# A change to a kernel

A Trainium2 kernel in raw Bass. Each change is traced through the code before it is run; then its result is given, and at the end why.

## The inputs

From the reference program:

~~~python
kernel_name = 'mk_gnn_resnorm_d4_gnn_r16_982e66'
~~~

The reference program's inputs, by name, type and shape:

~~~text
x: float32 [3125, 128]
src: int32 [103125]
dst: int32 [103125]
edge_type_3: int32 [103125]
L0_gnn_W: float32 [3, 128, 128]
L0_gnn_a_src: float32 [3, 128]
L0_gnn_a_dst: float32 [3, 128]
L0_gnn_b: float32 [3, 128]
L1_gnn_g_in: float32 [128]
L1_gnn_be_in: float32 [128]
L1_gnn_w1: float32 [128, 256]
L1_gnn_b1: float32 [256]
L1_gnn_g1: float32 [256]
L1_gnn_be1: float32 [256]
L1_gnn_w2: float32 [256, 128]
L1_gnn_b2: float32 [128]
L1_gnn_g2: float32 [128]
L1_gnn_be2: float32 [128]
L2_gnn_W: float32 [3, 128, 128]
L2_gnn_att_src: float32 [3, 4, 32]
L2_gnn_att_dst: float32 [3, 4, 32]
L2_gnn_bias: float32 [3, 128]
L2_gnn_rel_w: float32 [3]
L3_gnn_wq: float32 [128, 128]
L3_gnn_bq: float32 [128]
L3_gnn_wk: float32 [128, 128]
L3_gnn_bk: float32 [128]
L3_gnn_wv: float32 [128, 128]
L3_gnn_bv: float32 [128]
L3_gnn_wo: float32 [128, 128]
L3_gnn_bo: float32 [128]
L3_gnn_w1: float32 [128, 512]
L3_gnn_b1: float32 [512]
L3_gnn_w2: float32 [512, 128]
L3_gnn_b2: float32 [128]
L3_gnn_g1: float32 [128]
L3_gnn_be1: float32 [128]
L3_gnn_g2: float32 [128]
L3_gnn_be2: float32 [128]
~~~

## The kernel

This version passes the check below. Parts that the changes do not touch are left out, as marked.

~~~python
from contextlib import ExitStack
import concourse.bass as bass
from concourse import mybir
F32 = mybir.dt.float32
F16 = mybir.dt.float16
BF16 = mybir.dt.bfloat16
I32 = mybir.dt.int32
U32 = mybir.dt.uint32
ALU = mybir.AluOpType
ACT = mybir.ActivationFunctionType
AX = mybir.AxisListType
N = 3125
P = 125
NB = N // P
D = 128
PAD = 128
E = 103125
CH = P
NCH = E // CH
R = 3
DG = 5
NG = N // DG
GW = R * NB * DG
GE = GW + 1
SUB = 25
NSUB = E // SUB
ROW = CH // SUB
WIN = 2
NROWS = NSUB - ROW + 1
EPS = 1e-5
ROUND = 12582912.0
class Chain:
    def __init__(self, eng, sem, base=0):
        self.eng, self.sem, self.n, self.base = eng, sem, 0, base
    def __call__(self, ins):
        self.n += 1
        ins.then_inc(self.sem, 1)
        self.eng.wait_ge(self.sem, self.base + self.n)
def phase(body):
    def run(nc, K, *rest, **more):
        body(nc, K, nc.alloc_semaphore, *rest, **more)
    return run
def ready_first(eng, *values):
# ... lines 44 to 126 stand in the diff
                v.scalar_tensor_tensor(K.keys[:, :, 0], q[:], -float(P), fs, ALU.mult, ALU.add).then_inc(keys_ready, 1)
# ... lines 128 to 169 stand in the diff
                        for k in range(2):
                            n = 2 * w + k
                            pe.transpose(K.ps[0:P, j, n * P:(n + 1) * P], win[:, j, w, :, k],
                                         K.ident[0:P, 0:P]).then_inc(turned, 1)
@phase
def count_edges(nc, K, S):
    OHS = 5
    SLOTS = 25
    STEPS = NCH // SLOTS
# ... lines 179 to 181 left out
    with ExitStack() as ctx:
        sb = lambda name, shape, dt: ctx.enter_context(nc.sbuf_tensor(name, shape, dt))
        lo1 = sb("lo1", [P, P // DG, PAD, WIN], BF16)
# ... lines 185 to 188 left out
        (hot, counted, taken, summed, stored, cleared, diag, wide_hot, wide_used, moved) = (
            S("count_" + n) for n in ("hot", "counted", "taken", "summed", "stored", "cleared", "diag",
                                      "wide_hot", "wide_used", "moved"))
        with nc.Block() as block:
            @block.gpsimd
            def _(pool):
                pool.memset(stage[:], 0.0).then_inc(cleared, 1)
                pool.memset(total[:], 0.0).then_inc(cleared, 1)
                with pool.Fori(0, NB) as i:
                    pool.wait_ge(moved, 5 * i + 7)
                    for own in [stage[:, bass.ds(i % STAGES, 1), r, bass.ds(i, 1), 0:P] for r in range(R)] + \
                            [total[:, bass.ds(i % 2, 1), bass.ds(i, 1), 0:P]]:
                        own = own.rearrange("p a h d -> p (a h) d")
                        pool.tensor_tensor(own, own, K.ident16[0:P, 0:P].unsqueeze(1), ALU.add).then_inc(diag, 1)
            @block.vector
            def _(v):
                wide = v.value_load(K.wide[0:1, 0:1], min_val=0, max_val=1)
                with v.If(wide < 1):
                    with v.Fori(0, NB) as i:
                        for b in range(P // DG):
                            v.wait_ge(counted, i * (P // DG) + b + 1)
# ... lines 210 to 214 left out
                            for w in range(WIN):
                                ins = v.tensor_scalar(
                                    col1[:, b % OHS * WIN + w], K.iota_col[:],
                                    K.window_col[:, bass.ds(i * (P // DG) + b, 1), w], None, ALU.is_equal)
                            ins.then_inc(hot, 1)
                with v.Else():
                    with v.Fori(0, NG // OHS) as i:
                        for s in range(OHS):
                            with v.Fori(0, STEPS) as c:
                                v.wait_ge(wide_used, i * (OHS * STEPS) + s * STEPS + c + 1)
                                base = K.group_base[:, bass.ds(i * OHS + s, 1)]
                                for w in range(SLOTS):
                                    v.tensor_scalar(lo_wide[:, w], K.iota_col[:, 0:PAD],
                                                    K.keys[:, bass.ds(c * SLOTS + w, 1), 0], None, ALU.is_equal)
                                    ins = v.tensor_scalar(col1[:, w], K.iota_col[:], base,
# ... lines 230 to 233 left out
            def _(pe):
# ... lines 235 to 248 left out
                with pe.If(wide < 1):
                    with pe.Fori(0, NB) as i:
                        for b in range(P // DG):
# ... lines 252 to 254 left out
                            for w in range(WIN):
                                ins = pe.matmul(K.ps[0:P, s, 0:GW], lo1[:, b, 0:P, w], col1[:, s * WIN + w, 0:GW],
                                                start=(w == 0), stop=(w == WIN - 1))
                            ins.then_inc(counted, 1)
                            if b in ADDED:
                                add_up(i, ADDED.index(b), own=(b != ADDED[0]))
                with pe.Else():
                    pe.sem_inc(wide_used, 1)
                    def five_groups(i):
                        for s in range(OHS):
                            pe.wait_ge(taken, i * OHS + s + 1)
                            pe.matmul(K.ps[:, s, :], K.zeros[:, 0:128], K.zeros[:], start=True, stop=True)
                            with pe.Fori(0, STEPS) as c:
                                pe.wait_ge(wide_hot, i * (OHS * STEPS) + s * STEPS + c + 1)
                                for w in range(SLOTS):
                                    ins = pe.matmul(K.ps[0:P, s, 0:GW], lo_wide[:, w, 0:P], col1[:, w, 0:GW],
                                                    start=False, stop=False, skip_group_check=True)
                                ins.then_inc(wide_used, 1)
                            pe.matmul(K.ps[:, s, 0:128], K.zeros[:, 0:128], K.zeros[:, 0:128], start=False, stop=False,
                                      skip_group_check=True).then_inc(counted, 1)
# ... lines 275 to 282 left out
            def _(act):
                act.sem_inc(taken, OHS)
                act.wait_ge(cleared, 2)
                def move_total(i, n):
# ... lines 287 to 290 left out
                    for half, (h0, h1) in enumerate(HALVES):
                        ins = act.activation(total[:, bass.ds(slot, 1), h0:h1, 25 * q:25 * q + 25]
# ... lines 293 to 295 left out
                    ins.then_inc(moved, 1)
                with act.Fori(0, NB) as i:
                    act.wait_ge(stored, 64 * i + 64)
                    for b in range(P // DG):
                        act.wait_ge(counted, i * (P // DG) + b + 1 + OHS)
                        dst = stage[:, bass.ds(i % STAGES, 1), :, :, DG * b:DG * (b + 1)]
                        act.activation(dst.rearrange("p a r h d -> p (a r h) d"),
                                       K.ps[0:P, b % OHS, 0:GW].rearrange("p (x d) -> p x d", d=DG),
# ... lines 304 to 308 left out
            def _(sp):
                sp.sem_inc(stored, 64 * STAGES)
                with sp.Fori(0, NB) as i:
                    sp.wait_ge(diag, 4 * i + 4)
                    sp.wait_ge(stored, 64 * i + 64 * STAGES)
                    for r in range(R):
                        sp.dma_start(K.counts[r, :, bass.ds(i, 1)].rearrange("p a h d -> p (a h d)"),
                                     stage[:, bass.ds(i % STAGES, 1), r].rearrange("p a h d -> p (a h d)")).then_inc(stored, 16)
                    sp.dma_start(K.counts_all[:, bass.ds(i, 1)].rearrange("p a h d -> p (a h d)"),
# ... lines 318 to 378 stand in the diff
        @block.tensor
        def _(pe):
            for k in range(NB):
                pe.transpose(K.ps[:, k // 4, (k % 4) * P:(k % 4 + 1) * P], src[0:P, k, 0:D],
                             K.ident[0:P, 0:P]).then_inc(turned, 1)
        def move(eng, bank):
            eng.wait_ge(turned, min(4 * bank + 4, NB))
            w = min(4 * P, N - 4 * P * bank)
            out, got = dst[:, 4 * P * bank:4 * P * bank + w], K.ps[:, bank, 0:w]
            return out, got
        @block.vector
        def _(v):
            for bank in range(0, 7, 2):
                out, got = move(v, bank)
                v.tensor_copy(out, got)
        @block.scalar
        def _(act):
            for bank in range(1, 7, 2):
                out, got = move(act, bank)
                act.activation(out, got, ACT.Copy)
@phase
def turn_to_rows(nc, K, S, tag, src, dst, residual=None):
    turned = S(tag + "_turned")
    with nc.Block() as block:
        @block.tensor
        def _(pe):
            for k in range(NB):
                pe.transpose(K.ps[0:P, k // 4, (k % 4) * D:(k % 4 + 1) * D], src[:, k * P:(k + 1) * P],
                             K.ident[:]).then_inc(turned, 1)
        @block.vector
        def _(v):
            for bank in range(7):
                v.wait_ge(turned, min(4 * bank + 4, NB))
                n = min(4, NB - 4 * bank)
                out = dst[0:P, 4 * bank:4 * bank + n, 0:D]
                got = K.ps[0:P, bank, 0:n * D].rearrange("p (b f) -> p b f", f=D)
                if residual is None:
                    v.tensor_copy(out, got)
                else:
                    v.tensor_tensor(out, got, residual[0:P, 4 * bank:4 * bank + n, 0:D], ALU.add)
@phase
def batch_norm(nc, K, S, tag, z, out, g=None, b=None, relu=False, rows=None, bias=None):
    with ExitStack() as ctx:
        sb = lambda name, shape, dt: ctx.enter_context(nc.sbuf_tensor(tag + name, shape, dt))
# ... lines 423 to 425 left out
        own, rstd, turned, filled_v, filled_a = (S(tag + "_" + n) for n in
                                                 ("own", "rstd", "turned", "filledv", "filleda"))
        with nc.Block() as block:
            def bank(eng, m):
                eng.wait_ge(turned, min(4 * m + 4, NB))
# ... lines 431 to 434 left out
                def _(pe):
                    for k in range(NB):
                        pe.transpose(K.ps[:, k // 4, (k % 4) * P:(k % 4 + 1) * P], rows[0:P, k, 0:D],
                                     K.ident[0:P, 0:P]).then_inc(turned, 1)
# ... lines 439 to 465 left out
            def _(act):
                if rows is not None:
                    for m in range(1, 7, 2):
                        dst, got = bank(act, m)
                        act.activation(dst, got, ACT.Identity, bias=0.0 if bias is None else bias).then_inc(filled_a, 1)
                act.wait_ge(own, 3)
                act.activation(mv[:, 1:2], mv[:, 1:2], ACT.Sqrt).then_inc(rstd, 1)
                act.wait_ge(own, 5 + (g is not None) + (b is not None))
                act.activation(out[:, 1700:N], z[:, 1700:N], ACT.Relu if relu else ACT.Identity,
                               bias=sc[:, 1:2], scale=sc[:, 0:1])
# ... lines 476 to 479 left out
        sb = lambda name, shape, dt: ctx.enter_context(nc.sbuf_tensor(tag + name, shape, dt))
# ... lines 481 to 483 left out
        own, rstd = S(tag + "_own"), S(tag + "_rstd")
# ... lines 485 to 501 left out
            def _(act):
                act.wait_ge(own, 3)
                act.activation(mv[:, :, 1], mv[:, :, 1], ACT.Sqrt).then_inc(rstd, 1)
                act.wait_ge(own, 5)
                for k in range(BY_ACT):
                    act.activation(x[:, k], x[:, k], ACT.Identity, bias=shift[:, k:k + 1], scale=mv[:, k, 1:2])
@phase
def scores(nc, K, S, tag, k, counts, H, F, T):
    FH = D // H
    with ExitStack() as ctx:
        sb = lambda name, shape, dt: ctx.enter_context(nc.sbuf_tensor(tag + name, shape, dt))
# ... lines 513 to 522 left out
        (proj, projv, adp, adt, adz, adst, own, mx, mxr, asr, ur, tr, part, rest, vals_ready) = (
            S(tag + "_" + n) for n in ("proj", "projv", "adp", "adt", "adz", "adst", "own", "mx", "mxr", "asr",
                                       "ur", "tr", "part", "rest", "vals"))
        W = D + 2 * H
# ... lines 527 to 564 left out
            def _(pool):
                pool.memset(adr[:], 0.0).then_inc(adz, 1)
                pool.wait_ge(mx, 2)
                pool.partition_all_reduce(gmax[:, 1], gmax[:, 0], P, bass.bass_isa.ReduceOp.max).then_inc(mxr, 1)
            @block.sync
            def _(sp):
                for c in range(5):
                    sp.dma_start(T.ct[:, c], counts[:, 0:5, 5 * c:5 * c + 5]).then_inc(T.landed[c], 16)
                sp.wait_ge(adt, 7)
                sp.dma_start(K.ad_rows[0:H], adr[:]).then_inc(adst, 16)
                sp.wait_ge(adst, 16)
                sp.sem_inc(T.ad_landed, 16)
                sp.dma_start(T.ad[:, 0].rearrange("p h d -> p (h d)"),
                             K.ad_rows[0:H, 0:5].rearrange("h b d -> h (b d)").partition_broadcast(P)
                             ).then_inc(T.ad_landed, 16)
# ... lines 580 to 626 left out
def attention_one(nc, K, S, tag, counts, F, T, degree=False):
    AHEAD = 3
    with ExitStack() as ctx:
        sb = lambda name, shape, dt: ctx.enter_context(nc.sbuf_tensor(tag + name, shape, dt))
# ... lines 631 to 729 left out
def attention_heads(nc, K, S, tag, counts, H, F, T):
    AHEAD = 3
    HF = H * F
    by_act = lambda s: list(range(2 if s % 8 == 7 else 1, H))
    masks = [sum(len(by_act(i)) for i in range(s)) for s in range(NB + 1)]
    with ExitStack() as ctx:
        sb = lambda name, shape, dt: ctx.enter_context(nc.sbuf_tensor(tag + name, shape, dt))
# ... lines 737 to 742 left out
        with nc.Block() as block:
# ... lines 744 to 814 left out
            def _(pe):
                pe.sem_inc(used, 25)
                with pe.Fori(0, 5) as g:
                    for s in range(NB):
# ... lines 819 to 822 left out
                        for b in range(5):
# ... lines 824 to 832 left out
                            for p in range(2):
                                ins = pe.matmul(K.ps[:, b, 0:2 * HF].rearrange("p (h a f) -> p h a f", h=H, a=2)[:, :, 1],
# ... lines 835 to 837 left out
                            if s == NB - 1 and b < 4:
                                ins.then_inc(full, 1)
                        ins.then_inc(used, 1)
@phase
def gat_normalise(nc, K, S, tag, num, top, z, degree):
    with ExitStack() as ctx:
        rden = ctx.enter_context(nc.sbuf_tensor(tag + "rden", [P, NB], F32))
        own, root = S(tag + "_own"), S(tag + "_root")
        with nc.Block() as block:
# ... lines 847 to 859 left out
            def _(act):
                if degree:
                    act.wait_ge(own, 2)
                    act.activation(K.dinv[:], K.dinv[:], ACT.Sqrt).then_inc(root, 1)
@phase
def relation_sum(nc, K, S, tag, num, top, r):
    with ExitStack() as ctx:
        sb = lambda name, shape, dt: ctx.enter_context(nc.sbuf_tensor(tag + name, shape, dt))
        rden = sb("rden", [P, NB, 4], F32)
        own = S(tag + "_own")
        with nc.Block() as block:
            @block.vector
            def _(v):
                link = Chain(v, own)
                wr = K.relw[0:P, 3 + r:4 + r]
                link(v.reciprocal(rden[:], num[:, :, :, 32]))
                link(v.tensor_scalar(rden[:], rden[:], wr, top[:], ALU.mult, ALU.mult))
                link(v.tensor_tensor(num[:, :, :, 0:32], num[:, :, :, 0:32],
                                     rden[:].unsqueeze(3).to_broadcast([P, NB, 4, 32]), ALU.mult))
                x4 = K.x[:].rearrange("p b (h f) -> p b h f", h=4)
                link(v.tensor_tensor(x4, x4, num[:, :, :, 0:32], ALU.add))
                if r == 0:
                    bias = K.rows[0:P, 0:D]
                    link(v.tensor_scalar(bias, bias, wr, None, ALU.mult))
                    for i in range(1, R):
# ... lines 885 to 910 stand in the diff
        "ready", "part", "rest", "own", "greatest", "known", "scaling"))
    with ExitStack() as ctx:
        m = ctx.enter_context(nc.sbuf_tensor(tag + "m", [P, 2], F32))
        factor = ctx.enter_context(nc.sbuf_tensor(tag + "factor", [P, 1], F32))
        with nc.Block() as block:
            @block.sync
            def _(sp):
                for dst, src, landed in first:
                    sp.dma_start(dst, src).then_inc(landed, 16)
            @block.vector
            def _(v):
                link = Chain(v, own)
                if scale is not None:
                    link(v.tensor_tensor(val, val, scale[:].unsqueeze(2).to_broadcast([P, NB, D]), ALU.mult))
                v.tensor_reduce(m[:, 0:1], val, AX.XY, ALU.max, apply_absolute_value=True).then_inc(greatest, 1)
# ... lines 926 to 930 left out
                for q in range(5):
                    s = slice(5 * q, 5 * q + 5)
                    v.wait_ge(scaling, 1)
                    v.wait_ge(part, q + 1)
                    v.scalar_tensor_tensor(val[:, s], val[:, s], factor[:], parts[:, s, 0, 0:D], ALU.mult,
                                           ALU.subtract).then_inc(rest, 1)
            @block.gpsimd
            def _(pool):
                pool.wait_ge(greatest, 1)
                pool.partition_all_reduce(m[:, 1:2], m[:, 0:1], P, bass.bass_isa.ReduceOp.max).then_inc(known, 1)
            @block.scalar
            def _(act):
                act.wait_ge(scaling, 1)
                for q in range(5):
                    s = slice(5 * q, 5 * q + 5)
                    act.activation(parts[:, s, 0, 0:D], val[:, s], ACT.Copy, scale=factor[:]).then_inc(part, 1)
                for q in range(5):
                    s = slice(5 * q, 5 * q + 5)
                    act.wait_ge(rest, q + 1)
                    act.activation(parts[:, s, 1, 0:D], val[:, s], ACT.Copy)
@phase
def gather_in(nc, K, S, tag, ct, landed, parts, span, dst):
    used, full, drained = S(tag + "_used"), S(tag + "_full"), S(tag + "_drained")
    with nc.Block() as block:
        @block.sync
        def _(sp):
            with sp.Fori(1, 5) as g:
                for c in range(5):
                    sp.wait_ge(used, 5 * g + c + 1)
                    sp.dma_start(ct[:, c], K.counts_all[:, bass.ds(5 * g, 5), 5 * c:5 * c + 5]).then_inc(landed[c], 16)
        @block.tensor
        def _(pe):
            pe.sem_inc(used, 5)
            with pe.Fori(0, 5) as g:
                for s in range(NB):
                    if s % 5 == 0:
                        pe.wait_ge(landed[s // 5], 16 * g + 16)
                    for b in range(5):
                        if s == 0:
                            pe.wait_ge(drained, 5 * g + b + 1)
                        for p in range(2):
                            ins = pe.matmul(K.ps[:, b, 0:D], ct[:, s // 5, b, s % 5], parts[:, s, p],
# ... lines 973 to 978 left out
        def _(v):
            v.sem_inc(drained, 5)
            with v.Fori(0, 5) as g:
                for b in range(5):
                    if b < 4:
                        v.wait_ge(full, 4 * g + b + 1)
                    else:
                        v.wait_ge(used, 5 * g + 10)
                    v.tensor_scalar(dst[:, bass.ds(5 * g + b, 1)].rearrange("p a f -> p (a f)"), K.ps[0:P, b, 0:D],
                                    K.dinv[:, bass.ds(5 * g + b, 1)], span, ALU.mult, ALU.mult).then_inc(drained, 1)
@phase
def attend_to_keys(nc, K, S, tag, ct, landed, parts, span, qkv, att):
    W = D + 1
# ... lines 992 to 996 left out
        sb = lambda name, shape, dt: ctx.enter_context(nc.sbuf_tensor(tag + name, shape, dt))
# ... lines 998 to 1003 left out
        (turned, moved, used, drained, cleared, own, mult, red, centred, exped, turns) = (S(tag + "_" + n) for n in (
            "turned", "moved", "used", "drained", "cleared", "own", "mult", "red", "centred", "exped", "turns"))
# ... lines 1006 to 1008 left out
            def _(sp):
                with sp.Fori(1, 5) as c:
                    for g in range(5):
                        sp.wait_ge(turned, 25 * c + 5 * g + 5)
                        sp.dma_start(ct[:, g], K.counts_all[:, 5 * g:5 * g + 5, bass.ds(5 * c, 5)]).then_inc(landed[g], 16)
# ... lines 1014 to 1114 left out
    done, taken_a, taken_v = S(tag + "_done"), S(tag + "_takena"), S(tag + "_takenv")
# ... lines 1116 to 1119 left out
        def _(pe):
            for n, ((dst, terms, bias, func, add), m) in enumerate(steps):
                if n >= 8:
                    a = on_act[n - 8]
                    pe.wait_ge(taken_a if a else taken_v, sum(x == a for x in on_act[:n - 7]))
                w = min(500, N - 500 * m)
                for i, (wt, src) in enumerate(terms):
                    ins = pe.matmul(K.ps[:, n % 8, 0:w], wt, src[:, 500 * m:500 * m + w], start=(i == 0),
                                    stop=(i == len(terms) - 1))
                ins.then_inc(done, 1)
        @block.scalar
        def _(act):
            for n, ((dst, terms, bias, func, add), m) in enumerate(steps):
                if on_act[n]:
                    w = min(500, N - 500 * m)
                    act.wait_ge(done, n + 1)
                    act.activation(dst[:, 500 * m:500 * m + w], K.ps[:, n % 8, 0:w], func or ACT.Identity,
                                   bias=bias).then_inc(taken_a, 1)
# ... lines 1138 to 1150 left out
def linear_rows(nc, K, S, tag, terms, W, dst, bias=None):
    done, taken = S(tag + "_done"), S(tag + "_taken")
    with nc.Block() as block:
        @block.tensor
        def _(pe):
            for b in range(NB):
                if b >= 8:
                    pe.wait_ge(taken, b - 7)
                for i, (src, wt) in enumerate(terms):
                    ins = pe.matmul(K.ps[0:P, b % 8, 0:W], src[:, P * b:P * b + P], wt, start=(i == 0),
                                    stop=(i == len(terms) - 1))
                ins.then_inc(done, 1)
        @block.vector
        def _(v):
            for b in range(NB):
                v.wait_ge(done, b + 1)
                if bias is None:
                    v.tensor_copy(dst[:, b, 0:W], K.ps[0:P, b % 8, 0:W]).then_inc(taken, 1)
                else:
                    v.tensor_tensor(dst[:, b, 0:W], K.ps[0:P, b % 8, 0:W], bias, ALU.add).then_inc(taken, 1)
@phase
def load(nc, K, S, tag, pairs):
    landed = S(tag + "_landed")
    with nc.Block() as block:
        @block.sync
        def _(sp):
            for dst, src in pairs:
                sp.dma_start(dst, src).then_inc(landed, 16)
            sp.wait_ge(landed, 16 * len(pairs))
# ... lines 1180 to 1184 left out
COL, NCOL = {}, 0
for _name, _n in COLS:
    COL[_name] = NCOL
    NCOL += _n
ROW_RELW = 3 * D
# ... lines 1190 to 1193 left out
def build(nc, args, out):
    K, T = Names(), Names()
    K.src_in, K.dst_in, K.typ_in = (args[n] for n in ("src", "dst", "typ"))
    K.x_in, K.w_in, K.cols_in, K.rows_in = (args[n] for n in ("x_in", "w_in", "cols_in", "rows_in"))
    K.w1_in, K.w2_in, K.wq_in, K.wk_in = (args[n] for n in ("w1_in", "w2_in", "wq_in", "wk_in"))
    K.wv_in, K.wo_in, K.fw1_in, K.fw2_in = (args[n] for n in ("wv_in", "wo_in", "fw1_in", "fw2_in"))
    with ExitStack() as ctx:
        sb = lambda name, shape, dt: ctx.enter_context(nc.sbuf_tensor(name, shape, dt))
        S = lambda name: ctx.enter_context(nc.semaphore(name))
        col = lambda name, i=0: K.cols[:, COL[name] + i:COL[name] + i + 1]
        K.ps = ctx.enter_context(nc.psum_tensor("ps", [128, 8, 512], F32))
        K.counts = nc.dram_tensor("counts", [R, P, NB, NB, PAD], F16)
        K.counts_all = nc.dram_tensor("counts_all", [P, NB, NB, PAD], F16)
        K.sub_range = nc.dram_tensor("sub_range", [2, NSUB], F16)
        K.edge_keys = nc.dram_tensor("edge_keys", [2 * E], F32)
        K.windows = nc.dram_tensor("windows", [NSUB, 2 * CH], F32)
        K.ad_rows = nc.dram_tensor("ad_rows", [4, NB, PAD], F32)
        K.x = sb("x", [P, NB, D], F32)
        K.zT = sb("zT", [D, N], F32)
        K.wext = sb("wext", [D, 6, D + 8], F32)
        K.cols = sb("cols", [D, NCOL], F32)
        K.rows = sb("rows", [128, NROW], F32)
        K.relw = sb("relw", [128, 6], F32)
        K.ident = sb("ident", [128, 128], F32)
        K.ident16 = sb("ident16", [128, 128], F16)
        K.zeros = sb("zeros", [P, 512], BF16)
# ... lines 1220 to 1229 stand in the diff
                K.group_base = sb2("group_base", [P, NG], F32)
                K.iota_col = sb2("iota_col", [P, GE], F16)
                K.iota_pair = sb2("iota_pair", [P, PAD, WIN], F16)
# ... lines 1233 to 1239 stand in the diff
                sb3 = lambda name, shape, dt: c3.enter_context(nc.sbuf_tensor(tag + name, shape, dt))
                T.mv = sb3("mv", [P, NB, (4 if H == 1 else 6) * H * F], F16)
                T.top = sb3("top", [P, 1], F32)
                T.thr = sb3("thr", [P, 2, NB, H], F32)
                T.c = sb3("c", [P, NB, H, 2], F32)
                T.ct = sb3("ct", [P, 5, 5, 5, PAD], F16)
                T.ad = sb3("ad", [P, 2, H, 5 * PAD], F32)
                T.landed = [nc.alloc_semaphore(f"{tag}_landed{c}") for c in range(5)]
                T.ad_landed = nc.alloc_semaphore(tag + "_ad_landed")
# ... lines 1249 to 1269 left out
        with nc.cleanup_on_exit(), ExitStack() as c2:
            sb2 = lambda name, shape, dt: c2.enter_context(nc.sbuf_tensor(name, shape, dt))
# ... lines 1272 to 1303 left out
        with ExitStack() as c2:
            sb2 = lambda name, shape, dt: c2.enter_context(nc.sbuf_tensor(name, shape, dt))
            att = sb2("att3", [P, NB, D], F32)
            with ExitStack() as c3:
# ... lines 1308 to 1313 left out
                with nc.sbuf_tensor("parts3", [P, NB, 2, D + 1], F16) as parts, \
                        nc.sbuf_tensor("span3", [P, 1], F32) as span:
                    with nc.sbuf_tensor("ct3", [P, 5, 5, 5, PAD], F16) as ct:
# ... lines 1317 to 1342 left out
            def _(sp):
                sp.dma_start(out.rearrange("(b p) f -> p b f", p=P), K.x[:]).then_inc(stored, 16)
                sp.wait_ge(stored, 16)
# ... lines 1346 to 1349 left out
        def _(v):
            v.tensor_copy(ks[:, :, 0:D], qkv[:, :, D:2 * D])
        @block.gpsimd
        def _(pool):
            pool.memset(parts[:, :, 0, D:D + 1], 1.0)
            pool.memset(parts[:, :, 1, D:D + 1], 0.0)
# ... lines 1356 to 1371 left out
    cols = [i[k].reshape(-1, D) for k in (
        "L1_gnn_g_in", "L1_gnn_be_in", "L1_gnn_b1", "L1_gnn_g1", "L1_gnn_be1", "L1_gnn_b2", "L1_gnn_g2", "L1_gnn_be2",
        "L3_gnn_bo", "L3_gnn_b1", "L3_gnn_b2", "L3_gnn_g1", "L3_gnn_be1", "L3_gnn_g2", "L3_gnn_be2")]
# ... lines 1375 to 1386 left out
~~~

## The check

Each version is built for the chip and then run in the instruction-level simulator with its race detector on. The run must end, and the outputs must be finite and agree with the reference within bounds. A version can fail by a data race, a semaphore race, a deadlock, NaN or inf, wrong values, a read of memory that it has not written, or a refusal by the build. The simulator fills memory that was never written with NaN and refuses most reads of bytes that still belong to an earlier tile.

## Change 1, to the kernel above

~~~diff
--- before.py
+++ after.py
@@ -44,83 +44,111 @@
     for value in values:
         eng.compute_val(value)
 @phase
-def prepare_edges(nc, K, S):
+def prepare(nc, K, S):
+    HEAD = 112
+    CUT = 63
+    SPLIT = (slice(0, HEAD), slice(HEAD, P))
+    WHOLE = 816
     with ExitStack() as ctx:
         sb = lambda name, shape, dt: ctx.enter_context(nc.sbuf_tensor(name, shape, dt))
         ei = sb("ei", [P, 3, NCH], I32)
         ef = sb("ef", [P, 3, NCH], F32)
         q = sb("q", [P, NCH], F32)
         q5 = sb("q5", [P, NCH], F32)
-        mm = sb("mm", [P, 2, NCH // SUB], F16)
-        lohi = sb("lohi", [P, 2, NSUB], F16)
-        cmp = sb("cmp", [P, NSUB], F16)
+        top = sb("subtop", [P, NCH // SUB], F32)
+        above = sb("above", [P, NCH // SUB, NG], F16)
+        ones = sb("ones16", [P, P], F16)
+        picked = sb("picked", [P, P, DG], F32)
         gi = sb("gi", [P, DG], I32)
         gf = sb("gf", [P, DG], F32)
         gb = sb("gb", [P, DG], F32)
         wlo = sb("wlo", [P, DG], F32)
-        whi = sb("whi", [P, DG], F32)
         need = sb("need", [P, DG], F32)
         rows = sb("rows_of", [P, DG, WIN], U32)
         win = sb("win", [P, DG, WIN, CH, 2], F32)
-        big = sb("big", [P, 2], F32)
-        alln = sb("alln", [P, 1], F32)
+        seen = sb("seen", [P, DG, WIN * CH], F16)
+        found = sb("found", [P, 4], F32)
         flag = sb("flag", [1, 1], I32)
         ti = sb("ti", [P, NG], I32)
+        si = sb("si", [P, NG], I32)
+        order = sb("order", [P, NG], F16)
         ki = sb("ki", [P, GE], I32)
         pi = sb("pi", [P, PAD, 2], I32)
-        (loaded, iotas, own, mmout, mmin, keys_ready, keys_out, table, flag_ready, flag_in, shared, need_ready,
-         rows_ready, gathered, based, turned) = (S("prep_" + n) for n in
-            ("loaded", "iotas", "own", "mmout", "mmin", "keysr", "keyso", "table", "flagr", "flagin", "shared", "need",
-             "rowsr", "gath", "based", "turned"))
+        wt = sb("wt", [D, 6, D], F32)
+        a = sb("a", [D, 6, 8], F32)
+        m = sb("relm", [128, 2], F32)
+        (dst_loaded, src_loaded, consts, cleared, made, iotas, own, keys_ready, keys_out, table, compared, counted,
+         flag_ready, flag_in, shared, need_ready, rows_ready, gathered, based, turned, filled, wturned, wmoved, scored,
+         relw_ready, relw_exp) = (S("prep_" + n) for n in
+            ("dstin", "srcin", "consts", "cleared", "made", "iotas", "own", "keysr", "keyso", "table", "compared",
+             "counted", "flagr", "flagin", "shared", "need", "rowsr", "gath", "based", "turned", "filled", "wturned",
+             "wmoved", "scored", "relwr", "relwexp"))
         with nc.Block() as block:
             @block.sync
             def _(sp):
-                sp.dma_start(ei[:, 1], K.dst_in.rearrange("(p c) -> p c", p=P)).then_inc(loaded, 16)
-                sp.dma_start(ei[:, 0], K.src_in.rearrange("(p c) -> p c", p=P)).then_inc(loaded, 16)
-                sp.dma_start(ei[:, 2], K.typ_in.rearrange("(p c) -> p c", p=P)).then_inc(loaded, 16)
-                sp.wait_ge(mmout, 2)
-                sp.dma_start(K.sub_range[:].rearrange("a (p c) -> p a c", p=P), mm[:]).then_inc(mmin, 16)
-                sp.wait_ge(mmin, 16)
-                sp.dma_start(lohi[:].rearrange("p a c -> p (a c)"),
-                             K.sub_range[:].rearrange("a c -> (a c)").partition_broadcast(P)).then_inc(mmin, 16)
+                for h in SPLIT:
+                    sp.dma_start(ei[h, 1], K.dst_in.rearrange("(p c) -> p c", p=P)[h]).then_inc(dst_loaded, 16)
+                for k, edges in ((0, K.src_in), (2, K.typ_in)):
+                    for h in SPLIT:
+                        sp.dma_start(ei[h, k], edges.rearrange("(p c) -> p c", p=P)[h]).then_inc(src_loaded, 16)
+                sp.dma_start(K.cols[:], K.cols_in).then_inc(consts, 16)
+                sp.dma_start(K.wext[:, :, 0:D], K.w_in.rearrange("k f j -> f k j")).then_inc(consts, 16)
+                sp.dma_start(K.rows[:], K.rows_in.partition_broadcast(128)).then_inc(consts, 16)
+                for h in SPLIT:
+                    sp.dma_start(K.x[h], K.x_in.rearrange("(b p) f -> p b f", p=P)[h]).then_inc(consts, 16)
                 sp.wait_ge(keys_ready, 2)
-                sp.dma_start(K.edge_keys[:].rearrange("(p c) -> p c", p=P),
-                             K.keys[:].rearrange("p c k -> p (c k)")).then_inc(keys_out, 16)
-                sp.wait_ge(keys_out, 16)
+                for h in SPLIT:
+                    sp.dma_start(K.edge_keys[:].rearrange("(p c) -> p c", p=P)[h],
+                                 K.keys[h].rearrange("p c k -> p (c k)")).then_inc(keys_out, 16)
+                sp.wait_ge(keys_out, 32)
                 for phase in range(ROW):
                     n = (NROWS - 1 - phase) // ROW + 1
-                    sp.dma_start(K.windows[:].rearrange("(r s) e -> s r e", s=ROW)[phase, 0:n],
-                                 K.edge_keys[2 * SUB * phase:2 * SUB * phase + 2 * CH * n]
-                                 .rearrange("(r e) -> r e", e=2 * CH)).then_inc(table, 16)
+                    for r0, r1 in ((0, WHOLE), (WHOLE, n)):
+                        sp.dma_start(K.windows[:].rearrange("(r s) e -> s r e", s=ROW)[phase, r0:r1],
+                                     K.edge_keys[2 * SUB * phase + 2 * CH * r0:2 * SUB * phase + 2 * CH * r1]
+                                     .rearrange("(r e) -> r e", e=2 * CH)).then_inc(table, 16)
+                sp.wait_ge(consts, 80)
                 sp.wait_ge(flag_ready, 1)
                 sp.dma_start(K.wide[0:1, :], flag[:]).then_inc(flag_in, 16)
                 sp.wait_ge(flag_in, 16)
             @block.gpsimd
             def _(pool):
+                pool.iota(si[:], [[1, NG]], channel_multiplier=0).then_inc(iotas, 1)
+                pool.memset(K.ident[:], 0.0).then_inc(cleared, 1)
+                pool.memset(K.ident16[:], 0.0).then_inc(cleared, 1)
+                pool.memset(K.zeros[:], 0.0).then_inc(made, 1)
+                pool.wait_ge(cleared, 2)
+                for mat in (K.ident, K.ident16):
+                    pool.affine_select(out=mat[:], in_=mat[:], compare_op=ALU.not_equal, fill=1.0, base=0,
+                                       pattern=[[-1, 128]], channel_multiplier=1).then_inc(made, 1)
                 pool.iota(gi[:], [[P, DG]], channel_multiplier=1).then_inc(iotas, 1)
                 pool.iota(ti[:], [[GW, NG]], channel_multiplier=0).then_inc(iotas, 1)
                 pool.iota(ki[:], [[1, GE]], channel_multiplier=0).then_inc(iotas, 1)
                 pool.iota(pi[:], [[1, PAD], [0, 2]], channel_multiplier=0).then_inc(iotas, 1)
                 pool.wait_ge(rows_ready, WIN)
-                pool.wait_ge(table, 16 * ROW)
+                pool.wait_ge(table, 32 * ROW)
                 for j in range(DG):
                     for w in range(WIN):
                         pool.indirect_dma_start(win[:, j, w].rearrange("p e k -> p (e k)"), None, K.windows[0:NROWS],
                                                 bass.IndirectOffsetOnAxis(rows[:, j, w:w + 1], 0)).then_inc(gathered, 16)
                 pool.wait_ge(need_ready, 1)
-                pool.partition_all_reduce(alln[:], big[:, 0:1], P, bass.bass_isa.ReduceOp.max).then_inc(shared, 1)
+                pool.partition_all_reduce(found[:, 3:4], found[:, 2:3], P, bass.bass_isa.ReduceOp.add).then_inc(shared, 1)
             @block.vector
             def _(v):
                 link = Chain(v, own)
                 fs, fd, ft = ef[:, 0], ef[:, 1], ef[:, 2]
-                v.wait_ge(loaded, 48)
-                link(v.tensor_copy(ef[:], ei[:]))
+                link(v.memset(ones[:], 1.0))
+                v.wait_ge(iotas, 1)
+                link(v.tensor_copy(order[:], si[:]))
+                v.wait_ge(dst_loaded, 32)
+                link(v.tensor_copy(fd, ei[:, 1]))
                 link(v.tensor_scalar(q5[:], fd, -2.0, 1.0 / DG, ALU.add, ALU.mult))
                 link(v.tensor_scalar(q5[:], q5[:], ROUND, None, ALU.add))
                 link(v.tensor_scalar(q5[:], q5[:], -ROUND, None, ALU.add))
-                groups = q5[:].rearrange("p (c e) -> p c e", e=SUB)
-                v.tensor_reduce(mm[:, 0], groups, AX.X, ALU.min).then_inc(mmout, 1)
-                v.tensor_reduce(mm[:, 1], groups, AX.X, ALU.max).then_inc(mmout, 1)
+                v.wait_ge(src_loaded, 64)
+                v.tensor_copy(ft, ei[:, 2]).then_inc(own, 1)
+                link.n += 1
+                link(v.tensor_copy(fs, ei[:, 0]))
                 link(v.tensor_scalar(q[:], fs, -62.0, 1.0 / P, ALU.add, ALU.mult))
                 link(v.tensor_scalar(q[:], q[:], ROUND, None, ALU.add))
                 link(v.tensor_scalar(q[:], q[:], -ROUND, None, ALU.add))
@@ -128,42 +156,90 @@
                 link(v.scalar_tensor_tensor(fd, q5[:], float(GW - DG), fd, ALU.mult, ALU.add))
                 link(v.scalar_tensor_tensor(fd, ft, float(NB * DG), fd, ALU.mult, ALU.add))
                 v.scalar_tensor_tensor(K.keys[:, :, 1], q[:], float(DG), fd, ALU.mult, ALU.add).then_inc(keys_ready, 1)
-                v.wait_ge(iotas, 4)
+                link(v.tensor_reduce(top[:], q5[:].rearrange("p (c e) -> p c e", e=SUB), AX.X, ALU.max))
+                for c in range(NCH // SUB):
+                    v.tensor_scalar(above[:, c], order[:], top[:, c:c + 1], None, ALU.is_gt).then_inc(compared, 1)
+                v.wait_ge(iotas, 5)
                 link(v.tensor_copy(gf[:], gi[:]))
                 link(v.tensor_scalar(gb[:], gf[:], float(GW), None, ALU.mult))
-                link(v.tensor_copy(K.group_base[:], ti[:]))
-                link(v.tensor_copy(K.iota_col[:], ki[:]))
-                link(v.tensor_copy(K.iota_pair[:], pi[:]))
-                v.wait_ge(mmin, 32)
-                for j in range(DG):
-                    link(v.tensor_scalar(cmp[:], lohi[:, 1], gf[:, j:j + 1], None, ALU.is_lt, ALU.add,
-                                         accum_out=wlo[:, j:j + 1]))
+                v.tensor_copy(K.group_base[:], ti[:])
+                v.tensor_copy(K.iota_col[:], ki[:])
+                v.tensor_copy(K.iota_pair[:], pi[:])
+                v.wait_ge(made, 3)
+                v.wait_ge(counted, 2)
+                for n, (c0, c1) in enumerate(((0, CUT), (CUT, P))):
+                    v.tensor_tensor(picked[:, c0:c1], K.ps[0:P, 5 + n, 0:(c1 - c0) * DG].rearrange("p (c j) -> p c j", j=DG),
+                                    K.ident[0:P, c0:c1].unsqueeze(2).to_broadcast([P, c1 - c0, DG]),
+                                    ALU.mult).then_inc(own, 1)
+                link.n += 2
+                v.wait_ge(own, link.n)
+                link(v.tensor_reduce(wlo[:], picked[:].rearrange("p c j -> p j c"), AX.X, ALU.add))
                 for w in range(WIN):
                     link(v.tensor_scalar(need[:], wlo[:], float(NSUB - WIN * ROW), float(w * ROW), ALU.min, ALU.add))
                     link(v.tensor_copy(rows[:, :, w], need[:]))
                     v.sem_inc(rows_ready, 1)
-                for j in range(DG):
-                    link(v.tensor_scalar(cmp[:], lohi[:, 0], gf[:, j:j + 1], None, ALU.is_le, ALU.add,
-                                         accum_out=whi[:, j:j + 1]))
-                link(v.tensor_tensor(need[:], whi[:], wlo[:], ALU.subtract))
-                link(v.tensor_reduce(big[:, 0:1], need[:], AX.X, ALU.max))
-                link(v.tensor_tensor(cmp[:, 0:NSUB - 1], lohi[:, 1, 0:NSUB - 1], lohi[:, 0, 1:NSUB], ALU.is_gt))
-                link(v.tensor_reduce(big[:, 1:2], cmp[:, 0:NSUB - 1], AX.X, ALU.max))
-                v.scalar_tensor_tensor(big[:, 0:1], big[:, 1:2], float(NSUB), big[:, 0:1], ALU.mult,
-                                       ALU.add).then_inc(need_ready, 1)
+                v.wait_ge(consts, 80)
+                link(v.memset(a[:], 0.0))
+                for l in range(3):
+                    v.tensor_copy(a[:, l, 0:2], K.cols[:, COL["a"] + 2 * l:COL["a"] + 2 * l + 2]).then_inc(filled, 1)
+                for r in range(R):
+                    for h in range(4):
+                        part = slice(32 * h, 32 * h + 32)
+                        for side in range(2):
+                            c = COL["att"] + 2 * r + side
+                            v.tensor_copy(a[part, 3 + r, 4 * side + h:4 * side + h + 1],
+                                          K.cols[part, c:c + 1]).then_inc(filled, 1)
+                for n in range(2):
+                    v.wait_ge(wturned, 3 * n + 3)
+                    v.tensor_copy(wt[:, 3 * n:3 * n + 3], K.ps[:, n, 0:3 * D].rearrange("p (k f) -> p k f", f=D)
+                                  ).then_inc(wmoved, 1)
+                link(v.tensor_copy(K.relw[:, 0:3], K.rows[:, ROW_RELW:ROW_RELW + 3]))
+                link(v.tensor_reduce(m[:, 0:1], K.relw[:, 0:3], AX.X, ALU.max))
+                v.tensor_scalar(K.relw[:, 0:3], K.relw[:, 0:3], m[:, 0:1], None, ALU.subtract).then_inc(relw_ready, 1)
+                v.wait_ge(relw_exp, 1)
+                link(v.tensor_reduce(m[:, 0:1], K.relw[:, 3:6], AX.X, ALU.add))
+                link(v.reciprocal(m[:, 1:2], m[:, 0:1]))
+                v.tensor_scalar(K.relw[:, 3:6], K.relw[:, 3:6], m[:, 1:2], None, ALU.mult)
+                v.wait_ge(scored, 6)
+                v.tensor_copy(K.wext[:, :, D:D + 8], K.ps[:, 7, 0:48].rearrange("p (k a) -> p k a", a=8))
                 v.wait_ge(gathered, 16 * WIN * DG)
                 cols = win[:].rearrange("p j w e k -> p j (w e) k")[:, :, :, 1]
-                v.tensor_tensor(cols, cols, gb[:].unsqueeze(2).to_broadcast([P, DG, WIN * CH]),
-                                ALU.subtract).then_inc(based, 1)
-                v.wait_ge(shared, 1)
-                v.tensor_scalar(flag[:], alln[0:1, :], float(WIN * ROW), None, ALU.is_gt).then_inc(flag_ready, 1)
+                ins = v.tensor_tensor(cols, cols, gb[:].unsqueeze(2).to_broadcast([P, DG, WIN * CH]), ALU.subtract)
+                ins.then_inc(based, 1)
+                v.wait_ge(based, 1)
+                v.tensor_scalar(seen[:], cols, float(GW), None, ALU.is_lt, ALU.add, accum_out=found[:, 0:1])
+                link(v.tensor_scalar(seen[:], cols, 0.0, None, ALU.is_lt, ALU.add, accum_out=found[:, 1:2]))
+                v.tensor_tensor(found[:, 2:3], found[:, 0:1], found[:, 1:2], ALU.subtract).then_inc(need_ready, 1)
                 for j in range(DG):
                     v.wait_ge(turned, 2 * WIN * (j + 1))
                     got = K.ps[0:P, j, 0:2 * WIN * P].rearrange("p (w k g) -> p w k g", w=WIN, k=2)
                     for k, dst in enumerate((K.window_lo, K.window_col)):
                         v.tensor_copy(dst[:, P * j:P * j + P].rearrange("p g w -> p w g"), got[:, :, k])
+                v.wait_ge(shared, 1)
+                v.tensor_scalar(flag[:], found[0:1, 3:4], float(E), None, ALU.is_lt).then_inc(flag_ready, 1)
+            @block.scalar
+            def _(act):
+                act.wait_ge(relw_ready, 1)
+                act.activation(K.relw[:, 3:6], K.relw[:, 0:3], ACT.Exp).then_inc(relw_exp, 1)
             @block.tensor
             def _(pe):
+                pe.wait_ge(own, 1)
+                for c in range(NCH // SUB):
+                    pe.wait_ge(compared, c + 1)
+                    for n, (c0, c1) in enumerate(((0, CUT), (CUT, P))):
+                        ins = pe.matmul(K.ps[0:P, 5 + n, 0:(c1 - c0) * DG], ones[:], above[:, c, c0 * DG:c1 * DG],
+                                        start=(c == 0), stop=(c == NCH // SUB - 1))
+                        if c == NCH // SUB - 1:
+                            ins.then_inc(counted, 1)
+                pe.wait_ge(made, 3)
+                pe.wait_ge(consts, 80)
+                for k in range(6):
+                    pe.transpose(K.ps[:, k // 3, (k % 3) * D:(k % 3 + 1) * D], K.wext[:, k, 0:D],
+                                 K.ident[:]).then_inc(wturned, 1)
+                pe.wait_ge(filled, 27)
+                pe.wait_ge(wmoved, 2)
+                for k in range(6):
+                    pe.matmul(K.ps[:, 7, 8 * k:8 * k + 8], wt[:, k], a[:, k], start=True, stop=True).then_inc(scored, 1)
                 pe.wait_ge(based, 1)
                 for j in range(DG):
                     for w in range(WIN):
@@ -318,61 +394,6 @@
                                  total[:, bass.ds(i % 2, 1)].rearrange("p a h d -> p (a h d)")).then_inc(stored, 16)
                 sp.wait_ge(stored, 64 * NB + 64 * STAGES)
 @phase
-def load_constants(nc, K, S):
-    loaded, cleared, made = S("const_loaded"), S("const_cleared"), S("const_made")
-    with nc.Block() as block:
-        @block.sync
-        def _(sp):
-            sp.dma_start(K.x[:], K.x_in.rearrange("(b p) f -> p b f", p=P)).then_inc(loaded, 16)
-            sp.dma_start(K.cols[:], K.cols_in).then_inc(loaded, 16)
-            sp.dma_start(K.wext[:, :, 0:D], K.w_in.rearrange("k f j -> f k j")).then_inc(loaded, 16)
-            sp.wait_ge(loaded, 48)
-        @block.gpsimd
-        def _(pool):
-            pool.memset(K.ident[:], 0.0).then_inc(cleared, 1)
-            pool.memset(K.ident16[:], 0.0).then_inc(cleared, 1)
-            pool.memset(K.zeros[:], 0.0).then_inc(made, 1)
-            pool.wait_ge(cleared, 2)
-            for m in (K.ident, K.ident16):
-                pool.affine_select(out=m[:], in_=m[:], compare_op=ALU.not_equal, fill=1.0, base=0,
-                                   pattern=[[-1, 128]], channel_multiplier=1).then_inc(made, 1)
-@phase
-def score_weights(nc, K, S):
-    with ExitStack() as ctx:
-        sb = lambda name, shape, dt: ctx.enter_context(nc.sbuf_tensor(name, shape, dt))
-        wt = sb("wt", [D, 6, D], F32)
-        a = sb("a", [D, 6, 8], F32)
-        cleared, filled, turned, moved, scored = (S("sw_" + n) for n in
-                                                  ("cleared", "filled", "turned", "moved", "scored"))
-        with nc.Block() as block:
-            @block.vector
-            def _(v):
-                v.memset(a[:], 0.0).then_inc(cleared, 1)
-                v.wait_ge(cleared, 1)
-                for l in range(3):
-                    v.tensor_copy(a[:, l, 0:2], K.cols[:, COL["a"] + 2 * l:COL["a"] + 2 * l + 2]).then_inc(filled, 1)
-                for r in range(R):
-                    for h in range(4):
-                        rows = slice(32 * h, 32 * h + 32)
-                        for side in range(2):
-                            c = COL["att"] + 2 * r + side
-                            v.tensor_copy(a[rows, 3 + r, 4 * side + h:4 * side + h + 1],
-                                          K.cols[rows, c:c + 1]).then_inc(filled, 1)
-                for k in range(6):
-                    v.wait_ge(turned, k + 1)
-                    v.tensor_copy(wt[:, k], K.ps[:, k, 0:D]).then_inc(moved, 1)
-                v.wait_ge(scored, 6)
-                for k in range(6):
-                    v.tensor_copy(K.wext[:, k, D:D + 8], K.ps[:, k, D:D + 8])
-            @block.tensor
-            def _(pe):
-                for k in range(6):
-                    pe.transpose(K.ps[:, k, 0:D], K.wext[:, k, 0:D], K.ident[:]).then_inc(turned, 1)
-                pe.wait_ge(filled, 27)
-                for k in range(6):
-                    pe.wait_ge(moved, k + 1)
-                    pe.matmul(K.ps[:, k, D:D + 8], wt[:, k], a[:, k], start=True, stop=True).then_inc(scored, 1)
-@phase
 def turn_to_columns(nc, K, S, tag, src, dst):
     turned = S(tag + "_turned")
     with nc.Block() as block:
@@ -885,26 +906,6 @@
                         link(v.scalar_tensor_tensor(bias, K.rows[0:P, i * D:(i + 1) * D], K.relw[0:P, 3 + i:4 + i], bias,
                                                     ALU.mult, ALU.add))
                     v.tensor_tensor(K.x[:], K.x[:], bias.unsqueeze(1).to_broadcast([P, NB, D]), ALU.add)
-@phase
-def relation_weights(nc, K, S):
-    own, done = S("relw_own"), S("relw_exp")
-    with ExitStack() as ctx:
-        m = ctx.enter_context(nc.sbuf_tensor("relm", [128, 2], F32))
-        with nc.Block() as block:
-            @block.vector
-            def _(v):
-                link = Chain(v, own)
-                link(v.tensor_copy(K.relw[:, 0:3], K.rows[:, ROW_RELW:ROW_RELW + 3]))
-                link(v.tensor_reduce(m[:, 0:1], K.relw[:, 0:3], AX.X, ALU.max))
-                link(v.tensor_scalar(K.relw[:, 0:3], K.relw[:, 0:3], m[:, 0:1], None, ALU.subtract))
-                v.wait_ge(done, 1)
-                link(v.tensor_reduce(m[:, 0:1], K.relw[:, 3:6], AX.X, ALU.add))
-                link(v.reciprocal(m[:, 1:2], m[:, 0:1]))
-                v.tensor_scalar(K.relw[:, 3:6], K.relw[:, 3:6], m[:, 1:2], None, ALU.mult)
-            @block.scalar
-            def _(act):
-                act.wait_ge(own, 3)
-                act.activation(K.relw[:, 3:6], K.relw[:, 0:3], ACT.Exp).then_inc(done, 1)
 @phase
 def split_parts(nc, K, S, tag, val, parts, span, first, scale=None):
     ready, part, rest, own, greatest, known, scaling = (S(tag + "_" + n) for n in (
@@ -1220,10 +1221,6 @@
         K.dinv = sb("dinv", [P, NB], F32)
         K.dinv2 = sb("dinv2", [P, NB], F32)
         with nc.cleanup_on_exit():
-            load_constants(nc, K)
-            load(nc, K, "rows", [(K.rows[:], K.rows_in.partition_broadcast(128))])
-            score_weights(nc, K)
-            relation_weights(nc, K)
             with ExitStack() as c2:
                 sb2 = lambda name, shape, dt: c2.enter_context(nc.sbuf_tensor(name, shape, dt))
                 K.keys = sb2("keys", [P, NCH, 2], F32)
@@ -1233,7 +1230,7 @@
                 K.window_lo = sb2("window_lo", [P, NG, WIN], F16)
                 K.window_col = sb2("window_col", [P, NG, WIN], F32)
                 K.wide = sb2("wide", [1, 1], I32)
-                prepare_edges(nc, K)
+                prepare(nc, K)
                 count_edges(nc, K)
         def gat(tag, k, H, F, counts, finish, degree=False):
             with ExitStack() as c3:
~~~

### Trace

1. Hunks in order.
 - `prepare_edges` becomes `prepare`. `mm`, `lohi`, `cmp`, `whi`, `big` and `alln` go. `top`, `above`, `ones`, `picked`, `seen`, `found`, `si`, `order`, `wt`, `a` and `m` arrive, with many semaphores.
 - Sync: loads are split at partition 112, constants load here, and table copies are split at row 816.
 - Pool: adds `si`, the identities and the zeros. Its all-reduce becomes a sum.
 - Vector: the window start `wlo` comes from a count in PSUM banks 5 and 6. Score weights use banks 0, 1 and 7, and relation weights move in. The flag comes from a count of found edges.
 - Scalar gets the Exp. Tensor gets counting, weight transposes and scores.
 - `load_constants`, `score_weights`, `relation_weights` and their calls are removed.

2. Space. `above` is 33*625*2 = 41250 B. With `ei` and `ef` (19800), `q` and `q5` (6600), `win` (10000) and the small ones, the phase is about 95 KB. The visible outer tensors add about 48 KB, and `cols` and `rows` a few more. That is well below about 208 KiB.

3. Load counts. `dst_loaded` gets 2*16 = 32. `src_loaded` gets 4*16 = 64. `consts` gets cols, wext, rows and two halves of x = 80. `keys_out` gets 32. Every wait asks for the full total, which is what the Trainium skill's DMA page requires. `table` gets 5 phases * 2 * 16 = 160 = `32 * ROW`. Phase 0 has n = 825 and phases 1 to 4 have 824. Phase 4 ends at key 200+206000 = 206200, inside 206250. Closed.

4. Iotas. `si` increments first, and vector waits for 1 before `order`. The other four make 5, and `v.wait_ge(iotas, 5)` precedes `gi`, `ti`, `ki`, `pi`. `made` reaches 3 from zeros and two selects, before vector and tensor read `K.ident`. Closed.

5. Key arithmetic. `v.tensor_copy(ft, ei[:, 2]).then_inc(own, 1)` with `link.n += 1` keeps the chain count, and the next link waits for both. `q5` is the destination divided by 5, 0 to 624. Each step reading it is behind a link. `keys_ready` still reaches 2.

6. PSUM counting. Column halves are 63*5 = 315 and 62*5 = 310, in banks 5 and 6, each below 512. Trip c=0 starts, c=32 stops; each trip waits `compared >= c+1`. `pe.wait_ge(own, 1)` covers `ones`. Each bank has one accumulation group. `counted` reaches 2 and vector then reads. Sums reach at most 4125, exact in fp32.

7. Does the picked column match the group of the slot? `pool.iota(si[:], [[1, NG]], channel_multiplier=0)` gives column g the value g, and `order` copies it. `picked[:, c, j]` reads column 5c+j and keeps only c = p through the identity. So `wlo[p, j]` counts sub-blocks whose maximum is below 5p+j. But `pool.iota(gi[:], [[P, DG]], channel_multiplier=1)` gives slot (p, j) group p+125j, `gb` is that times 375, and `dst[:, P * j:P * j + P]` files slot (p, j) at group 125j+p. Slot (1, 0) gets the start of group 5 but belongs to group 1. Slot (0, 1) gets group 1 but belongs to 125. Slots (0, 0) and (124, 4) agree. The windows are fetched for the wrong groups, unlike the old `gf[:, j:j + 1]` comparison. This is a real defect.

8. Are the wrong rows in range? `need` is at most 4115+5 = 4120, and `K.windows[0:NROWS]` has rows 0 to 4120. No out-of-bounds access follows.

9. Do wrong windows reach the counts? `cols` minus `gb` is compared with `GW` and with 0, and the difference counts edges inside the slot's own group. With sorted edges nearly all slots find none, so the total is far below E = 103125. `found[0:1, 3:4]` `is_lt` E gives flag 1. `K.wide` becomes 1 and `count_edges` takes its `Else` branches. Those use `K.keys`, `K.group_base` and `K.iota_col`, not the windows. `group_base` is linear, so the values there should be correct. The defect does not give wrong values; it forces the slow branch.

10. Cost of the slow branch. The loops are `Fori(0, NG // OHS)` = 125, s = 5, `STEPS` = 33, `SLOTS` = 25: 515625 slots. Each has two vector `tensor_scalar` and one 125x375 matmul: 1031250 vector instructions and 515625 matmuls. The narrow branch needs 625*2 = 1250 counting matmuls, so counting matmuls grow about 412 times. Step by step, that can exhaust a run limit. The limit itself is not printed.

11. Does that branch wait forever? `pe.sem_inc(wide_used, 1)` lets the vector's first wait of 1 pass. Tensor waits `wide_hot` and returns `wide_used` per step. `taken` starts at 5, and its first waits are 1 to 5. The remaining increments are left out. No cycle shows in print.

12. Score weights. `filled` gets 3+3*4*2 = 27. Transposes 0-2 land in bank 0 and 3-5 in bank 1; vector waits 3, then 6. `wmoved` 2 precedes the score matmuls in bank 7 at columns 0:48. These are independent single matmuls, so clearing bits harms no sum. `scored` 6 precedes the copy into `K.wext`. Banks 0-4 are rewritten only after `based`, which is later on vector. No collision.

13. Relation weights. `relw_ready` follows the subtraction, scalar writes columns 3:6, and `relw_exp` gates the sum. The second write of `m[:, 0:1]` comes after that wait. The removed blocks' waits have replacements: `consts` 80 on sync, vector and tensor.

14. Found counters. The first `tensor_scalar` into `seen` and `found[:, 0:1]` has no increment; the second is linked. The subtraction waits for the second, and the Trainium skill calls the VectorE queue strict FIFO, so the later completion covers the first. Both write `seen`, which nobody reads. Whether a detector objects to two writes by one engine is not stated by the Trainium skill; a small risk remains.

15. Gathering and ending. `gathered` 160 matches `16 * WIN * DG`. Pool's all-reduce waits `need_ready`, which comes after those gathers. `shared` then gates the flag and sync stores it. No cycle.

16. Weighing. The certain defect is the linear `order` in step 7. It is masked numerically by step 9, and its consequence is more than 1.5 million extra simulated instructions. The contest is between a correct but very slow run and a run that does not finish in time. The unlinked writes to `seen` come third. The forecast leans slightly towards the timeout.

Verdict before the run: it deadlocks (chance of passing: 42 in 100).

### Result

The version failed with a data race.

~~~text
RaceCondition: Single-core race (core 0)
WRITE(seen) without proper synchronization with prior op WRITE(seen) which is DVE instruction #100, but this WRITE is only synchronized with DVE instructions through #99.
Prior Instruction I-274 : DVE TensorScalarPtr wait:S[prep_based]>=1 out=[dt.float16@seen_set:[[1250, 125], [1, 1250]], dt.float32@found_set:[[4, 125], [1, 1]]] in=[dt.float32@win_set+1:[[2500, 125], [2, 1250]], 375] op0=AluOpType.is_lt reverse0=False op1=AluOpType.add reverse1=False apply_transpose=False is_tensor_scalar_addr=False is_scalar_tensor_tensor=False is_tensor_tensor_scan=False negate_second_output=False 
Current Instruction I-275 : DVE TensorScalarPtr out=[dt.float16@seen_set:[[1250, 125], [1, 1250]], dt.float32@found_set+1:[[4, 125], [1, 1]]] in=[dt.float32@win_set+1:[[2500, 125], [2, 1250]], 0] op0=AluOpType.is_lt reverse0=False op1=AluOpType.add reverse1=False apply_transpose=False is_tensor_scalar_addr=False is_scalar_tensor_tensor=False is_tensor_tensor_scan=False negate_second_output=False  update:S[prep_own]++1
~~~

## Why change 1 failed

Another version passed the same check. Against the failing version:

~~~diff
--- before.py
+++ after.py
@@ -113,7 +113,7 @@
                 sp.wait_ge(flag_in, 16)
             @block.gpsimd
             def _(pool):
-                pool.iota(si[:], [[1, NG]], channel_multiplier=0).then_inc(iotas, 1)
+                pool.iota(si[:], [[1, P], [P, DG]], channel_multiplier=0).then_inc(iotas, 1)
                 pool.memset(K.ident[:], 0.0).then_inc(cleared, 1)
                 pool.memset(K.ident16[:], 0.0).then_inc(cleared, 1)
                 pool.memset(K.zeros[:], 0.0).then_inc(made, 1)
@@ -207,7 +207,7 @@
                 ins = v.tensor_tensor(cols, cols, gb[:].unsqueeze(2).to_broadcast([P, DG, WIN * CH]), ALU.subtract)
                 ins.then_inc(based, 1)
                 v.wait_ge(based, 1)
-                v.tensor_scalar(seen[:], cols, float(GW), None, ALU.is_lt, ALU.add, accum_out=found[:, 0:1])
+                link(v.tensor_scalar(seen[:], cols, float(GW), None, ALU.is_lt, ALU.add, accum_out=found[:, 0:1]))
                 link(v.tensor_scalar(seen[:], cols, 0.0, None, ALU.is_lt, ALU.add, accum_out=found[:, 1:2]))
                 v.tensor_tensor(found[:, 2:3], found[:, 0:1], found[:, 1:2], ALU.subtract).then_inc(need_ready, 1)
                 for j in range(DG):
~~~

The pair is named. The first count, `v.tensor_scalar(seen[:], cols, float(GW), ... accum_out=found[:, 0:1])`, is I-274. It waits for `prep_based` but updates no semaphore. The next line, I-275, writes all of `seen` again, and nothing printed waits for I-274 in between. `Chain` waits only after an instruction that it is given, so linking the second count orders nothing before it. The message says the same: I-275 is synchronized through DVE instruction #99, while the prior write is #100.

The message shows the rule for such a pair: two overlapping VectorE writes need a completion wait or an explicit drain between them, even on one engine. In the repair, `link(...)` around the first count adds the increment and the wait, which is a true ordering.

For the reported bytes only the checker objects. Both writes are on VectorE, and no printed line reads `seen`. The result of the first count that is used is `found[:, 0:1]`. It is read after a wait on the later count's completion, with that count standing between. The Trainium skill's VectorE page reports that one intervening DVE op, or a semaphore, removes the stale read it measured.

The change of the `si` iota does not touch this race. It repairs a separate fault.

The trace in hindsight. Step 14 held the real cause and let it go. It found that the first count "has no increment", then used strict FIFO to cover the later subtraction. That answers the read of `found`, not the second write of `seen`. Whether the checker objects to that second write was left open as "a small risk", and the pair was ranked third. The code showed the pattern: `Chain.__call__` increments and waits after each linked operation, yet the first count stands outside it directly before a write of the same tile.

Step 16 leaned towards a timeout, and the verdict was a deadlock, although step 11 found no cycle. It rested on a run limit that step 10 says is not printed; a long finite branch is not a deadlock.

Step 7's second fault is real, and the passing version does not have it: `[[1, P], [P, DG]]` puts p+125j in column 5p+j. The step miscounted the agreeing slots. 5p+j = p+125j gives p = 31j, so (31, 1), (62, 2) and (93, 3) agree as well. The forced wide branch of steps 9 and 10 was not run.

To carry over. When two adjacent VectorE instructions in raw code write the same bytes of a scratch tile, check that the first has its own increment and that a wait on it precedes the second, or that an explicit drain stands between them. Under this checker, in-order issue and a tile nobody reads do not excuse the pair.
